# Decoder layer: biased attention, selective state scan and routed expert feed-forward

A Trainium2 kernel in raw Bass, and a series of changes to it. Each change is traced through the code, then its result is given.

The kernel runs one decoder layer over 4 batches of 256 tokens, with a separate instruction stream per engine and explicit semaphores between them. In the main loop over batches and 8 head groups, the tensor engine computes scores, weighted values and the scan's row broadcasts. The scalar engine takes exponentials and copies PSUM out, while the vector engine takes maxima, writes `dBu` into PSUM bank 4 and runs the scan. From this loop up to `route(BATCH - 1)`, transposes and small products share bank 7 (banks 7, 0 and 1 at the end) as numbered fills counted by `tail_pe` and `tail_dve`. After routing, 11 slots of 128 rows go through the experts, with gate products in banks 0 and 1 and up products in banks 2 and 3; `keep_warm` matmuls, whose results nobody uses, fill the tensor engine's pauses.

## The inputs

The reference program's inputs, by name, type and shape:

~~~text
x: float32 [4, 256, 256]
ctx_1024: float32 [4, 256, 128]
L0_attn_wq: float32 [256, 256]
L0_attn_wk: float32 [256, 256]
L0_attn_wv: float32 [256, 256]
L0_attn_wo: float32 [256, 256]
L0_attn_rel_pos: float32 [127, 8]
L0_xattn_in_proj_w: float32 [256, 128]
L0_xattn_conv_w: float32 [256, 1, 4]
L0_xattn_conv_b: float32 [256]
L0_xattn_x_proj_w: float32 [40, 256]
L0_xattn_dt_proj_w: float32 [256, 8]
L0_xattn_dt_proj_b: float32 [256]
L0_xattn_A_log: float32 [256, 16]
L0_xattn_D: float32 [256]
L0_ffn_Wr: float32 [256, 4]
L0_ffn_br: float32 [4]
L0_ffn_Wg: float32 [4, 256, 1024]
L0_ffn_Wu: float32 [4, 256, 1024]
L0_ffn_Wd: float32 [4, 1024, 256]
~~~

## The kernel

This version passes the check below. Parts that the changes do not touch are left out, as marked.

~~~python
from contextlib import ExitStack
import concourse.bass as bass
from concourse import mybir
F32 = mybir.dt.float32
BF16 = mybir.dt.bfloat16
F16 = mybir.dt.float16
I32 = mybir.dt.int32
U32 = mybir.dt.uint32
ALU = mybir.AluOpType
ACT = mybir.ActivationFunctionType
AX = mybir.AxisListType
P = 128
BATCH, SEQ, DM = 4, 256, 256
TOK = BATCH * SEQ
TT = TOK // P
KT = DM // P
HEADS, DH = 32, 8
HALF = 512
DC = 128
STATES, TAPS, RANK = 16, 4, 8
PAD = TAPS - 1
PB = PAD + SEQ
TABLE = 127
ROWS = 6 * DH
QUADS = HEADS // 4
VW = DH + 1
SPREAD = 2 * SEQ - 1
QB = P // 2
EXPERTS, DFF = 4, 1024
FT = DFF // P
SLOTS = TT + EXPERTS - 1
EPS = 1e-5
KEEP_WARM = 60
LOG1P = [0.99999994, -0.499994934, 0.333190948, -0.24842976, 0.191059828, -0.136631951, 0.0782253519,
         -0.0295048691, 0.00523260189]
RSQRT_SEED = 0x5F3759DF
FAR = 2048
def decoder_layer(nc, x, ctx_in, wq, wk, wv, wo, rel_pos, in_proj_w, conv_w, conv_b, x_proj_w, dt_proj_w,
                  dt_proj_b, A_log, D, Wr, br, Wg, Wu, Wd, out):
    with ExitStack() as stack:
        def sb(name, shape, dt=F32):
            return stack.enter_context(nc.sbuf_tensor(name, shape, dt))
        def sem(name):
            return stack.enter_context(nc.semaphore(name))
        def dram(name, shape, dt):
            return nc.dram_tensor(name, shape, dt, kind="Internal").ap()
        diag_d = dram("diag_d", (1, SPREAD), F32)
        qp_d = [dram(f"qp{i}_d", (DM, TOK), BF16) for i in range(3)]
        kp_d = [dram(f"kp{i}_d", (DM, TOK), BF16) for i in range(3)]
        x2_d = dram("x2_d", (TOK, DM), F32)
        xres = sb("xres", [P, TT, DM])
        identf = sb("identf", [P, P])
        flip = sb("flip", [P, P], F16)
        woT = sb("woT", [P, KT, DM])
        vaug = sb("vaug", [P, TT, HEADS, VW])
        flip2 = sb("flip2", [P, QB], F16)
        hank_hi = sb("hank_hi", [P, KT, SEQ], F16)
        hank2 = sb("hank2", [P, SEQ // QB, SEQ], F16)
        yT = sb("yT", [P, KT, TOK])
        wr_s = sb("wr_s", [P, KT, EXPERTS])
        br_s = sb("br_s", [P, EXPERTS])
        stats = sb("stats", [P, TT, 6])
        mv = sb("mv", [P, TT, 2])
        rstd = sb("rstd", [P, TT])
        nwt = sb("nwt", [P, TT])
        veps = sb("veps", [P, TT])
        ARENA = 41 * 1024
        arena = sb("arena", [P, ARENA])
        top = [0]
        def carve(cols, *shape, dt=F32, rows=P):
            a = arena[0:rows, top[0]:top[0] + cols]
            top[0] += cols
            assert top[0] <= ARENA, top[0]
            if dt != F32:
                a = a.bitcast(dt)
            if len(shape) == 2:
                a = a.rearrange("p (a b) -> p a b", a=shape[0])
            if len(shape) == 3:
                a = a.rearrange("p (a b c) -> p a b c", a=shape[0], b=shape[1])
            return a
        stacks = [carve(HEADS // 2 * SEQ // 2, HEADS // 2, SEQ, dt=BF16) for _ in range(4)]
        qst, kst = stacks[0::2], stacks[1::2]
        stacks_top = top[0]
        prob = [carve(4 * SEQ) for _ in range(4)]
        ctxS = [carve(QUADS * SEQ, QUADS, SEQ) for _ in range(2)]
        ctxn = carve(DM)
        ctxnT = carve(KT * P)
        negm = [carve(2 * HEADS, 2, HEADS) for _ in range(2)]
        negmT = [carve(SEQ // 2, dt=BF16, rows=HEADS // 2) for _ in range(2)]
        rcp = carve(16)
        acol = carve(KT * STATES, KT, STATES)
        lg = carve(TT * EXPERTS, TT, EXPERTS)
        weights_at = stacks_top + 4096 + 4096 + 1024
        assert top[0] <= weights_at
        top[0] = weights_at
        wg_s = carve(EXPERTS * KT * DFF)
        wu_s = carve(EXPERTS * KT * DFF)
        wd_s = carve(EXPERTS * FT * DM)
        weights_end = top[0]
        late_at = weights_at + (EXPERTS + 1) * KT * DFF
        top[0] = late_at
        dts = carve(KT * TOK, KT, TOK)
        dtu_at = top[0]
        dtu = carve(KT * TOK, KT, TOK)
        bc3 = carve(TOK, 2, TOK, dt=BF16, rows=96)
        sel = carve(STATES * P // 2, STATES, P, dt=BF16, rows=96)
        tiles_at = top[0]
        dA = [carve(HALF, KT, SEQ) for _ in range(4)]
        hst = [carve(HALF, KT, SEQ) for _ in range(4)]
        cs = [carve(SEQ) for _ in range(3)]
        gate_at = weights_end - 3 * KT * SEQ
        assert top[0] <= gate_at and gate_at >= weights_end - FT * DM
        top[0] = gate_at
# ... lines 114 to 196 left out
        assert top[0] <= weights_at
        rows_s = sb("rows_s", [P, SLOTS, DM])
        ps = stack.enter_context(nc.psum_tensor("ps", [P, 8, HALF], F32))
        dBu = ps[:, 4, :].rearrange("p (k l) -> p k l", k=KT)
        ld_ctx = sem("ld_ctx")
        ld_x = sem("ld_x")
        ld_w = sem("ld_w")
        ld_misc = sem("ld_misc")
        consts = sem("consts")
        pe_fill = sem("pe_fill")
        act_evac = sem("act_evac")
        dve_evac = sem("dve_evac")
        conv_done = sem("conv_done")
        conv_tanh = sem("conv_tanh")
        u_ready = sem("u_ready")
        split_ready = sem("split_ready")
        dbu_ready = sem("dbu_ready")
        row_order = sem("row_order")
        sp_exp = sem("sp_exp")
        hc_ready = sem("hc_ready")
        a_exp = sem("a_exp")
        dt_ready = sem("dt_ready")
        scan_in = sem("scan_in")
        bc_ready = sem("bc_ready")
        bc_taken = sem("bc_taken")
        da_ready = sem("da_ready")
        scanned = sem("scanned")
        y_added = sem("y_added")
        dve_mark = sem("dve_mark")
        dve_order = sem("dve_order")
        act_order = sem("act_order")
        pool_order = sem("pool_order")
        part_ready = [[sem(f"part_ready{n}{i}") for i in range(3)] for n in range(2)]
        part_out = [sem(f"part_out{i}") for i in range(3)]
        diag_ready = sem("diag_ready")
        diag_out = sem("diag_out")
        hank_in = sem("hank_in")
        hank_ready = sem("hank_ready")
        ones_rows = sem("ones_rows")
        stack_in = [[sem(f"stack_in{b}{h}") for h in range(2)] for b in range(2)]
        a_scores = sem("a_scores")
        a_max = sem("a_max")
        m_ready = [sem(f"m_ready{h}") for h in range(2)]
        m_in = [sem(f"m_in{h}") for h in range(2)]
        b_scores = sem("b_scores")
        p_ready = sem("p_ready")
        pv_done = sem("pv_done")
        pv_out = sem("pv_out")
        tail_pe = sem("tail_pe")
        tail_dve = sem("tail_dve")
        x1_ready = sem("x1_ready")
        sg_ready = sem("sg_ready")
        gated_ready = sem("gated_ready")
        x2_ready = sem("x2_ready")
        logit_dve = sem("logit_dve")
        gate_exp = sem("gate_exp")
        oh_ready = sem("oh_ready")
        count_pe = sem("count_pe")
        hot_ready = sem("hot_ready")
        idx_pe = sem("idx_pe")
        x2_out = sem("x2_out")
        idx_ready = sem("idx_ready")
        rows_in = [sem(f"rows_in{s}") for s in range(SLOTS)]
        xrow_ready = sem("xrow_ready")
        xt_pe = sem("xt_pe")
        w_in = sem("w_in")
        xcur_ready = sem("xcur_ready")
        gu_done = sem("gu_done")
        ge_ready = sem("ge_ready")
        h_ready = sem("h_ready")
        ht_pe = sem("ht_pe")
        ht_ready = sem("ht_ready")
        y_done = sem("y_done")
        z_ready = sem("z_ready")
        row_ready = sem("row_ready")
        out_done = sem("out_done")
        block = stack.enter_context(nc.Block())
        F_CTX, F_INW, F_DTW, F_XIN, F_XT, F_WT, F_Q, F_V, F_LOW, F_DT, F_K, F_B, F_C = \
            0, 2, 3, 4, 8, 12, 16, 20, 24, 26, 30, 34, 36
        FILLS = 38
        DVE_FILLS = [F_INW] + list(range(F_Q, F_V)) + list(range(F_K, F_B))
        N_CTX = 9 * 16
        def wait_evac(eng, j):
            if j in DVE_FILLS:
                eng.wait_ge(dve_evac, DVE_FILLS.index(j) + 1)
            else:
                eng.wait_ge(act_evac, j + 1 - sum(i < j for i in DVE_FILLS))
        A_UNITS = {slot: [] for slot in [(0, -2), (0, -1)] + [(b, qd) for b in range(BATCH) for qd in range(QUADS)]}
        for b in range(BATCH):
            for i in range(32):
                if b == 0:
                    slot = (0, (-2, -2, -1, 0, 1)[i // 8 if i < 16 else 2 + (i - 16) // 6])
                else:
                    slot = (b - 1, i // 4 if i < 16 else 4 + (i - 16) // 6)
                A_UNITS[slot].append((b, i // 2, i % 2))
        A_DONE, count = {}, 0
        for slot in A_UNITS:
# ... lines 294 to 297 left out
        def quarter(units, i):
            return units[len(units) * i // 4:len(units) * (i + 1) // 4]
        END_BANKS = (7, 0, 1)
        QKC = [(0, 0), (1, 0), (2, 0), (0, 1), (1, 1), (0, 2)]
        SCALE = float(DH) ** -0.5
# ... lines 303 to 340 left out
            def load_stack(b, hh):
                for c, (qi, ki) in enumerate(QKC):
                    lo = 64 * hh + DH * c
                    for st, src, i in ((qst, qp_d, qi), (kst, kp_d, ki)):
                        sp.dma_start(st[b % 2][lo:lo + DH, :, :],
                                     src[i][hh * P:(hh + 1) * P, b * SEQ:(b + 1) * SEQ]
                                     .rearrange("(h d) t -> d h t", d=DH)).then_inc(stack_in[b % 2][hh], 16)
            def send_max(b, hh):
                sp.wait_ge(m_ready[hh], b + 1)
                sp.dma_start(qst[b % 2][64 * hh + ROWS:64 * hh + ROWS + 1, :, :], negmT[hh]).then_inc(m_in[hh], 16)
# ... lines 351 to 359 left out
            def load_gate_up(dst, src, e):
                for k in range(KT):
                    sp.dma_start(dst[:, (e * KT + k) * DFF:(e * KT + k + 1) * DFF],
                                 src[e, k * P:(k + 1) * P, :]).then_inc(w_in, 16)
            early = [(wg_s, Wg, e) for e in range(EXPERTS)] + [(wu_s, Wu, 0)]
            def load_down(e):
                sp.dma_start(wd_s[:, e * FT * DM:(e + 1) * FT * DM].rearrange("p (k f) -> p k f", k=FT),
                             Wd[e].rearrange("(k p) f -> p k f", p=P)).then_inc(w_in, 16)
            def store_x2(b):
                sp.wait_ge(x2_ready, b + 1)
                sp.dma_start(x2_d.rearrange("(t p) c -> p t c", p=P)[:, 2 * b:2 * b + 2, :],
                             xres[:, 2 * b:2 * b + 2, :]).then_inc(x2_out, 16)
# ... lines 372 to 396 left out
        def _(pool):
            g = nc.gpsimd
            order = [0]
            def link(ins):
                order[0] += 1
                ins.then_inc(pool_order, 1)
                pool.wait_ge(pool_order, order[0])
# ... lines 404 to 462 left out
            for m in range(STATES * BATCH):
# ... lines 464 to 466 left out
                h = hst[m % 4]
                pool.wait_ge(scanned, m + 5)
                pool.wait_ge(bc_taken, m + 1)
                g.tensor_tensor(h, h, cs[m % 3].rearrange("p (o l) -> p o l", o=1).broadcast_to([P, KT, SEQ]),
# ... lines 471 to 476 left out
            def gather(s):
                g.indirect_dma_start(out=rows_s[:, s, :], out_offset=None, in_=x2_d,
                                     in_offset=bass.IndirectOffsetOnAxis(ap=idx[:, s:s + 1], axis=0),
                                     bounds_check=TOK - 1, oob_is_err=False).then_inc(rows_in[s], 16)
            def hand_row(s):
                pool.wait_ge(rows_in[s], 16)
                if s:
                    pool.wait_ge(xt_pe, s)
                g.tensor_copy(xrow, rows_s[:, s, :]).then_inc(xrow_ready, 1)
            def scatter(s):
                pool.wait_ge(row_ready, s + 2)
                g.indirect_dma_start(out=out.rearrange("b s d -> (b s) d"),
                                     out_offset=bass.IndirectOffsetOnAxis(ap=idx[:, s:s + 1], axis=0),
                                     in_=rows_s[:, s, :], in_offset=None,
                                     bounds_check=TOK - 1, oob_is_err=False).then_inc(out_done, 16)
# ... lines 492 to 508 left out
        def _(pe):
            mm = nc.tensor.matmul
            def begin(j):
                if j >= 8:
                    wait_evac(pe, j - 8)
                return j % 8
# ... lines 515 to 520 left out
            R = RANK + 2 * STATES
# ... lines 522 to 577 left out
                                  start=(k == 0), stop=(k == KT - 1))
                    last.then_inc(pe_fill, 1)
            project_u(F_LOW, xpD, RANK)
            wait_evac(pe, F_LOW + 1)
            for k in range(KT):
                for hf in range(2):
                    bank = begin(F_DT + 2 * k + hf)
                    mm(ps[:, bank, :], dtwT[:, k * P:(k + 1) * P], dtlow[:, hf * HALF:(hf + 1) * HALF],
                       start=True, stop=True).then_inc(pe_fill, 1)
            project_x(1, F_K)
            project_u(F_B, xpB, 96)
            project_u(F_C, xpC, 96)
            wait_evac(pe, F_K + 3)
            pe.wait_ge(hank_ready, 1)
            def keep_warm(count, bank=7):
                for _ in range(count):
                    mm(ps[:, bank, :], flip[:, :], hank_hi[:, :, :].rearrange("p q k -> p (q k)"), start=True,
                       stop=True)
            keep_warm(KEEP_WARM)
            wait_evac(pe, FILLS - 1)
            def spread(m):
                b, n = m // STATES, m % STATES
                if m:
                    pe.wait_ge(bc_taken, m)
                    pe.wait_ge(dbu_ready, m)
                if n == 0:
                    pe.wait_ge(split_ready, b + 1)
                for i in range(2):
                    last = mm(ps[:, 5, i * SEQ:(i + 1) * SEQ], sel[:, n, :],
                              bc3[:, i, b * SEQ:(b + 1) * SEQ], start=True, stop=True)
                last.then_inc(bc_ready, 1)
            pe.wait_ge(hank_ready, 1)
            def scores_a(b, pair, qt, n):
                bank = n % 2
                hh, h0 = pair // 8, 2 * pair % 16
                if n >= 2:
                    pe.wait_ge(a_max, n - 1)
                lo = 64 * hh
                for i in range(2):
                    mm(ps[:, bank, i * SEQ:(i + 1) * SEQ], qst[b % 2][lo:lo + ROWS, h0 + i, qt * P:(qt + 1) * P],
                       kst[b % 2][lo:lo + ROWS, h0 + i, :], start=(i == 0), stop=False, skip_group_check=True)
                mm(ps[:, bank, :].rearrange("p (h k) -> p h k", h=2), flip[:, :],
                   hank_hi[:, qt:qt + 1, :].broadcast_to([P, 2, SEQ]), start=False, stop=True,
                   skip_group_check=True).then_inc(a_scores, 1)
            def scores_b(b, qd, kt, pr):
                n = 4 * (QUADS * b + qd) + 2 * kt + pr
                if n >= 2:
                    pe.wait_ge(p_ready, n - 1)
                hh, h0 = qd // 4, 4 * qd % 16
                lo, hi = 64 * hh, 64 * hh + ROWS + 1
                bank = 2 + n % 2
                for i in range(2):
                    h = h0 + 2 * pr + i
                    mm(ps[:, bank, i * SEQ:(i + 1) * SEQ], kst[b % 2][lo:hi, h, kt * P:(kt + 1) * P],
                       qst[b % 2][lo:hi, h, :], start=(i == 0), stop=False, skip_group_check=True)
                view = ps[:, bank, :].rearrange("p (h q) -> p h q", h=2)
                for c in range(SEQ // QB):
                    last = mm(view[:, :, c * QB:(c + 1) * QB],
                              hank2[:, SEQ // QB - 1 - c, kt * P:(kt + 1) * P],
                              flip2[:, :].rearrange("p (o k) -> p o k", o=1).broadcast_to([P, 2, QB]),
                              start=False, stop=True, skip_group_check=True)
                last.then_inc(b_scores, 1)
            def weigh(b, qd):
                n = QUADS * b + qd
                pe.wait_ge(pv_out, n + 1)
                pe.wait_ge(p_ready, 4 * n + 4)
                for kt in range(KT):
                    for j in range(4):
                        last = mm(ps[32 * j:32 * j + VW, 6, 0:SEQ], vaug[:, 2 * b + kt, 4 * qd + j, :],
                                  prob[2 * (n % 2) + kt][:, j * SEQ:(j + 1) * SEQ],
                                  start=(kt == 0), stop=(kt == KT - 1), skip_group_check=True)
                last.then_inc(pv_done, 1)
            misc, ending = [0], [0]
            def misc_begin():
                if ending[0]:
                    ending[0] += 1
                    pe.wait_ge(tail_dve, misc[0] - (len(END_BANKS) - 1 if ending[0] > len(END_BANKS) else 0))
                elif misc[0]:
                    pe.wait_ge(tail_dve, misc[0])
                misc[0] += 1
            def bank():
                return END_BANKS[(ending[0] - 2) % len(END_BANKS)] if ending[0] else 7
            def all_out():
                pe.wait_ge(tail_dve, misc[0])
            def turn_max(b, hh):
                pe.wait_ge(a_max, A_DONE[b, hh])
                misc_begin()
                for qt in range(KT):
                    last = nc.tensor.transpose(ps[0:HEADS // 2, bank(), qt * P:(qt + 1) * P],
                                               negm[b % 2][:, qt, 16 * hh:16 * hh + 16], identf[:, :])
                last.then_inc(tail_pe, 1)
            def tail(b, step):
                qt, k = step // 4, step % 4
                if k < 2:
                    pe.wait_ge(pv_out, QUADS * (b + 1) + 1)
                else:
                    all_out()
                misc_begin()
                if k < 2:
                    for i in range(4):
                        last = nc.tensor.transpose(ps[:, bank(), i * P:(i + 1) * P],
                                                   ctxS[b % 2][:, 4 * k + i, qt * P:(qt + 1) * P], identf[:, :])
                elif k == 2:
                    for i in range(KT):
                        last = nc.tensor.transpose(ps[:, bank(), i * P:(i + 1) * P], ctx_rows(qt)[:, i * P:(i + 1) * P],
                                                   identf[:, :])
                else:
                    for i in range(KT):
                        last = mm(ps[:, bank(), 0:DM], ctx_cols(qt)[:, i * P:(i + 1) * P], woT[:, i, :], start=(i == 0),
                                  stop=(i == KT - 1))
                last.then_inc(tail_pe, 1)
            def ctx_rows(qt):
                return (prob[0] if qt and ending[0] else ctxn)[:, 0:DM]
            def ctx_cols(qt):
                return prob[0][:, DM:2 * DM] if qt and ending[0] else ctxnT
            def turn_back(b):
                pe.wait_ge(gated_ready, b + 1)
                misc_begin()
                for i in range(4):
                    lt, k = i // 2, i % 2
                    last = nc.tensor.transpose(ps[:, bank(), i * P:(i + 1) * P], gated[:, k, lt * P:(lt + 1) * P],
                                               identf[:, :])
                last.then_inc(tail_pe, 1)
            def turn_x2(b):
                pe.wait_ge(x2_ready, b + 1)
                misc_begin()
                for i in range(4):
                    k, lt = i // 2, i % 2
                    last = nc.tensor.transpose(ps[:, bank(), i * P:(i + 1) * P], xres[:, 2 * b + lt, k * P:(k + 1) * P],
                                               identf[:, :])
                last.then_inc(tail_pe, 1)
            def route(b):
                all_out()
                misc_begin()
                for lt in range(2):
                    for k in range(KT):
                        last = mm(ps[:, bank(), lt * EXPERTS:(lt + 1) * EXPERTS], x2T[:, k, lt * P:(lt + 1) * P],
                                  wr_s[:, k, :], start=(k == 0), stop=(k == KT - 1))
                last.then_inc(tail_pe, 1)
            pe.wait_ge(stack_in[0][0], 16 * 12)
            for unit in A_UNITS[0, -2]:
                scores_a(*unit)
                keep_warm(1)
            turn_max(0, 0)
            spread(0)
            pe.wait_ge(stack_in[0][1], 16 * 12)
            for unit in A_UNITS[0, -1]:
                scores_a(*unit)
            pe.wait_ge(tail_dve, 1)
            keep_warm(9)
            for b in range(BATCH):
                for qd in range(QUADS):
                    if qd % 4 == 0:
                        pe.wait_ge(m_in[qd // 4], 16 * (b + 1))
                    if qd in (0, 4) and b + 1 < BATCH:
                        pe.wait_ge(stack_in[(b + 1) % 2][qd // 4], 16 * 12 * ((b + 1) // 2 + 1))
                    for i in range(4):
                        m = 2 * (QUADS * b + qd) + i // 2 + 1
                        if i % 2 == 1 and m < STATES * BATCH:
                            spread(m)
                        for unit in quarter(A_UNITS[b, qd], i):
                            scores_a(*unit)
                        scores_b(b, qd, i // 2, i % 2)
                        if i == 1 and (b or qd):
                            weigh(b - (qd == 0), (qd - 1) % QUADS)
                        if b and 1 <= qd <= 4 and i % 2 == 1:
                            tail(b - 1, 2 * (qd - 1) + i // 2)
                        if b and (qd, i) == (6, 3):
                            turn_back(b - 1)
                        if (b, qd, i) == (0, 2, 3):
                            turn_max(0, 1)
                        if b + 1 < BATCH and (qd, i) in ((5, 1), (7, 1)):
                            turn_max(b + 1, qd // 7)
                        if b >= 2 and (qd, i) == (0, 3):
                            turn_x2(b - 2)
                        if b >= 2 and (qd, i) == (1, 2):
                            route(b - 2)
            weigh(BATCH - 1, QUADS - 1)
            ending[0] = 1
            for step in (0, 1, 4, 5):
                tail(BATCH - 1, step)
            turn_x2(BATCH - 2)
            for step in (2, 6, 3, 7):
                tail(BATCH - 1, step)
            route(BATCH - 2)
            pe.wait_ge(p_ready, 4 * QUADS * BATCH)
            keep_warm(16, 2)
            turn_back(BATCH - 1)
            keep_warm(16, 2)
            turn_x2(BATCH - 1)
            route(BATCH - 1)
            keep_warm(8, 2)
            pe.wait_ge(oh_ready, 1)
            pe.wait_ge(consts, 4)
            oh_cols = ohb.rearrange("p e t -> p (e t)")
            mm(ps[:, 5, 0:EXPERTS * TT], ltri, oh_cols, start=True, stop=True)
            mm(ps[:, 6, 0:EXPERTS * TT], ones_b, oh_cols, start=True, stop=True).then_inc(count_pe, 1)
            keep_warm(20, 4)
            for t in range(TT):
                pe.wait_ge(hot_ready, t + 1)
                for s in range(SLOTS):
                    last = mm(ps[:, 7, 4 * s:4 * s + 3], onehot[t][:, s * P:(s + 1) * P], tokg[:, t, 0:3],
                              start=(t == 0 and s == 0), stop=(t == TT - 1), skip_group_check=True)
            last.then_inc(idx_pe, 1)
            def turn_x(s):
                pe.wait_ge(xrow_ready, s + 1)
                pe.wait_ge(xcur_ready, s + 1)
                for k in range(KT):
                    last = nc.tensor.transpose(ps[:, 7, k * P:(k + 1) * P], xrow[:, k * P:(k + 1) * P],
                                               identf[:, :])
                last.then_inc(xt_pe, 1)
            def gate_up(s, e):
                pe.wait_ge(xcur_ready, s + 2)
                for w, b0 in ((wg_s, 0), (wu_s, 2)):
                    for fh in range(2):
                        for k in range(KT):
                            last = mm(ps[:, b0 + fh, :], xcur[:, k, :],
                                      w[:, bass.ds((e * KT + k) * DFF + fh * HALF, HALF)], start=(k == 0),
                                      stop=(k == KT - 1))
                last.then_inc(gu_done, 1)
            def turn_h(s):
                pe.wait_ge(h_ready, s + 1)
                for f in range(FT):
                    last = nc.tensor.transpose(ps[:, 4 + f // 4, (f % 4) * P:(f % 4 + 1) * P],
                                               hcur[:, f * P:(f + 1) * P], identf[:, :])
                last.then_inc(ht_pe, 1)
            def down(s, e):
                pe.wait_ge(ht_ready, s + 1)
                pe.wait_ge(z_ready, s + 1)
                for f in range(FT):
                    last = mm(ps[:, 6, 0:DM], hT[:, f, :], wd_s[:, bass.ds((e * FT + f) * DM, DM)], start=(f == 0),
                              stop=(f == FT - 1))
                last.then_inc(y_done, 1)
            def expert_of(s):
                return pe.value_load(e_int[0:1, bass.ds(s, 1)], min_val=0, max_val=EXPERTS - 1)
            keep_warm(16, 4)
            pe.wait_ge(idx_ready, 1)
            turn_x(0)
            pe.wait_ge(w_in, 16 * 20)
            gate_up(0, expert_of(0))
            turn_x(1)
            keep_warm(8, 4)
            turn_h(0)
            with pe.Fori(1, SLOTS - 1) as s:
                gate_up(s, expert_of(s))
                turn_x(s + 1)
                down(s - 1, expert_of(s - 1))
                turn_h(s)
            gate_up(SLOTS - 1, expert_of(SLOTS - 1))
            down(SLOTS - 2, expert_of(SLOTS - 2))
            turn_h(SLOTS - 1)
            down(SLOTS - 1, expert_of(SLOTS - 1))
        @block.scalar
        def _(act):
            A = nc.scalar.activation
            def filled(j):
                act.wait_ge(pe_fill, j + 1)
                return j % 8
            act.wait_ge(ld_ctx, N_CTX)
            A(acol, alog, ACT.Exp).then_inc(a_exp, 1)
            for j in range(2):
                bank = filled(F_CTX + j)
                A(ctxT[:, j * HALF:(j + 1) * HALF], ps[:, bank, :], ACT.Copy).then_inc(act_evac, 1)
            bank = filled(F_DTW)
            A(dtwT, ps[0:RANK, bank, 0:DM], ACT.Copy).then_inc(act_evac, 1)
            act.wait_ge(consts, 2)
            for k in range(KT):
                for hf in range(2):
                    bank = filled(F_XIN + 2 * k + hf)
                    A(xin[:, k, 2 * hf:2 * hf + 2, PAD:PB], ps[:, bank, :].rearrange("p (b l) -> p b l", b=2),
                      ACT.Copy).then_inc(act_evac, 1)
            for k in range(KT):
                for hf in range(2):
                    bank = filled(F_XT + 2 * k + hf)
                    A(xT[:, k, hf * HALF:(hf + 1) * HALF], ps[:, bank, :], ACT.Copy).then_inc(act_evac, 1)
            for w in range(4):
                bank = filled(F_WT + w)
                dst = wT[:, w * KT:(w + 1) * KT, :] if w < 3 else woT[:, :, :]
                A(dst.rearrange("p k o -> p (k o)"), ps[:, bank, :], ACT.Copy).then_inc(act_evac, 1)
            def first_parts(n, f, sc):
                for m in range(KT):
                    for hf in range(2):
                        bank = filled(f + 2 * m + hf)
                        A(parts[n][0][:, m, hf * HALF:(hf + 1) * HALF], ps[:, bank, :], ACT.Copy,
                          scale=sc).then_inc(part_ready[n][0], 1)
            def second_part(n):
                act.wait_ge(dve_evac, 1 + 4 * (n + 1))
                A(parts[n][1], rest[n], ACT.Copy).then_inc(part_ready[n][1], 1)
# ... lines 866 to 895 left out
            def decay(m):
                b, n = m // STATES, m % STATES
                act.wait_ge(scanned, m + 1 if m >= 4 else 4)
                for k in range(KT):
                    A(dA[m % 4][:, k, 1:SEQ], dts[:, k, b * SEQ + 1:(b + 1) * SEQ], ACT.Exp,
                      scale=acol[:, k, n:n + 1]).then_inc(da_ready, 1)
# ... lines 902 to 904 left out
            def take_bc(m):
                act.wait_ge(bc_ready, m + 1)
                if m >= 3:
                    act.wait_ge(hc_ready, m - 2)
                A(cs[m % 3], ps[:, 5, SEQ:2 * SEQ], ACT.Copy).then_inc(bc_taken, 1)
            def copy_context(n):
                act.wait_ge(pv_done, n + 1)
                if n >= 2 * QUADS and n % QUADS == 0:
                    act.wait_ge(x1_ready, n // QUADS - 1)
                A(ctxS[n // QUADS % 2][:, n % QUADS, :], ps[:, 6, 0:SEQ], ACT.Copy).then_inc(pv_out, 1)
            def squash(b):
                act.wait_ge(x1_ready, b + 1)
                A(sg, xres[:, 2 * b:2 * b + 2, :], ACT.Tanh, scale=0.5).then_inc(sg_ready, 1)
            take_bc(0)
            for n in range(4 * QUADS * BATCH):
# ... lines 920 to 923 left out
                A(prob[2 * (slot % 2) + kt][:, pr * HALF:(pr + 1) * HALF], ps[:, 2 + n % 2, :],
                  ACT.Exp).then_inc(p_ready, 1)
                if n % 2 == 0 and n // 2 + 1 < STATES * BATCH:
                    take_bc(n // 2 + 1)
# ... lines 928 to 939 left out
            def take_x(s):
                act.wait_ge(xt_pe, s + 1)
                act.wait_ge(gu_done, s + 1)
                A(xcur.rearrange("p k t -> p (k t)"), ps[:, 7, 0:DM], ACT.Copy).then_inc(xcur_ready, 1)
            def silu_gate(s):
                act.wait_ge(gu_done, s + 2)
                A(ge, ps[:, 0:2, :].rearrange("p b c -> p (b c)"), ACT.Silu).then_inc(ge_ready, 1)
            def put_hT(s):
                act.wait_ge(ht_pe, s + 1)
                A(hT.rearrange("p f t -> p (f t)"), ps[:, 4:6, :].rearrange("p b c -> p (b c)"),
                  ACT.Copy).then_inc(ht_ready, 1)
# ... lines 951 to 963 left out
        def _(dve):
            v = nc.vector
            order = [0]
            def link(ins):
                order[0] += 1
                ins.then_inc(dve_order, 1)
                dve.wait_ge(dve_order, order[0])
            R = RANK + 2 * STATES
# ... lines 972 to 1012 left out
            def third_part(n):
                dve.wait_ge(part_ready[n][1], 1)
                v.tensor_tensor(parts[n][2], rest[n], parts[n][1], ALU.subtract).then_inc(part_ready[n][2], 1)
            for i in range(4):
                leave(0, i)
            dve.wait_ge(hank_in, 64)
            v.tensor_copy(hank_hi[:, :, :], hankel)
            link(v.tensor_copy(hank2[:, :, :], hankel2))
            link(v.tensor_tensor(hank2[QB:P, :, :], hankel2[QB:P, :, :], hank2[QB:P, :, :], ALU.subtract))
            dve.sem_inc(hank_ready, 1)
            def maxima(b, pair, qt, n):
                dve.wait_ge(a_scores, n + 1)
                v.tensor_reduce(negm[b % 2][:, qt, 2 * pair:2 * pair + 2],
                                ps[:, n % 2, :].rearrange("p (h k) -> p h k", h=2), axis=AX.X,
                                op=ALU.max).then_inc(a_max, 1)
            third_part(0)
            dve.wait_ge(a_exp, 1)
            v.tensor_scalar_mul(acol, acol, -1.0)
            wait_evac(dve, F_DT + 3)
            units = list(A_UNITS[0, -2])
            for k in range(KT):
                dve.wait_ge(sp_exp, k + 1)
                link(v.tensor_scalar_mul(tb[:, k, :], spt[:, k, :], LOG1P[-1]))
                for step, c in enumerate(LOG1P[-2::-1]):
                    v.scalar_tensor_tensor(out=tb[:, k, :], in0=tb[:, k, :], scalar=c, in1=spt[:, k, :],
                                           op0=ALU.add, op1=ALU.mult).then_inc(dve_order, 1)
                    order[0] += 1
                    if k == 0 and 1 <= step <= 4:
                        leave(1, step - 1)
                    if (k, step) == (0, 6):
                        third_part(1)
                    if k == 1 and step >= 5:
                        for _ in range(2):
                            maxima(*units.pop(0))
                    dve.wait_ge(dve_order, order[0])
                link(v.tensor_tensor(dts[:, k, :], dts[:, k, :], tb[:, k, :], ALU.add))
            dve.wait_ge(pe_fill, FILLS)
            dve.sem_inc(dt_ready, 1)
            link(v.tensor_tensor(dtu[:, :, 0:SEQ], dts[:, :, 0:SEQ], u[:, :, 0:SEQ], ALU.mult))
            for i in range(4):
                v.memset(dA[i][:, :, 0:1], 0.0).then_inc(scanned, 1)
            wait_evac(dve, F_B)
            link(v.memset(ps[:, 6, :], 0.0))
            dve.sem_inc(pv_out, 1)
            dve.sem_inc(scan_in, 1)
            def inject(m):
                b = m // STATES
                dve.wait_ge(bc_taken, m + 1)
                if m % STATES == 0:
                    dve.wait_ge(split_ready, b + 1)
                dve.wait_ge(scanned, m + 4)
                v.tensor_tensor(dBu, dtu[:, :, b * SEQ:(b + 1) * SEQ],
                                ps[:, 5, 0:SEQ].rearrange("p (o l) -> p o l", o=1).broadcast_to([P, KT, SEQ]),
                                ALU.mult).then_inc(dbu_ready, 1)
            def scan(m):
                flat = "p k l -> p (k l)"
                dve.wait_ge(dbu_ready, m + 1)
                dve.wait_ge(da_ready, 2 * m + 2)
                if m >= 4:
                    dve.wait_ge(y_added, m - 3)
                v.tensor_tensor_scan(out=hst[m % 4].rearrange(flat), data0=dA[m % 4].rearrange(flat),
                                     data1=dBu.rearrange(flat), initial=0.0, op0=ALU.mult,
                                     op1=ALU.add).then_inc(scanned, 1)
            misc, ending = [0], [0]
            def misc_filled():
                if ending[0]:
                    ending[0] += 1
                misc[0] += 1
                dve.wait_ge(tail_pe, misc[0])
            def bank():
                return END_BANKS[(ending[0] - 2) % len(END_BANKS)] if ending[0] else 7
            def ctx_rows(qt):
                return (prob[0] if qt and ending[0] else ctxn)[:, 0:DM]
            def ctx_cols(qt):
                return prob[0][:, DM:2 * DM] if qt and ending[0] else ctxnT
            def put_max(b, hh):
                misc_filled()
                if b:
                    dve.wait_ge(m_in[hh], 16 * b)
                link(v.tensor_scalar_mul(negmT[hh], ps[0:HEADS // 2, bank(), 0:SEQ], -1.0))
                dve.sem_inc(m_ready[hh], 1)
                dve.sem_inc(tail_dve, 1)
            def tail(b, step):
                qt, k = step // 4, step % 4
                misc_filled()
                if k < 2:
                    dve.wait_ge(tail_dve, misc[0] - 1)
                    quad = ps[:, bank(), :].rearrange("p (h c) -> p h c", c=32)
                    link(v.reciprocal(rcp.rearrange("p (h o) -> p h o", o=1), quad[:, :, DH:VW]))
                    v.tensor_tensor(ctx_rows(qt)[:, k * P:(k + 1) * P].rearrange("p (h d) -> p h d", d=DH),
                                    quad[:, :, 0:DH],
                                    rcp.rearrange("p (h o) -> p h o", o=1).broadcast_to([P, 16, DH]),
                                    ALU.mult).then_inc(tail_dve, 1)
                elif k == 2:
                    v.tensor_copy(ctx_cols(qt), ps[:, bank(), 0:DM]).then_inc(tail_dve, 1)
                else:
                    t = 2 * b + qt
                    v.tensor_tensor(xres[:, t, :], xres[:, t, :], ps[:, bank(), 0:DM], ALU.add).then_inc(tail_dve, 1)
                    dve.wait_ge(tail_dve, misc[0])
                    link(v.bn_stats(stats[:, t, :], xres[:, t, :]))
                    link(v.bn_aggr(mv[:, t, :], stats[:, t, :]))
# ... lines 1114 to 1120 left out
            def newton(b):
                two = slice(2 * b, 2 * b + 2)
                vb, rb, wb = veps[:, two], rstd[:, two], nwt[:, two]
                link(v.tensor_tensor(wb, rb, rb, ALU.mult))
                link(v.tensor_tensor(wb, wb, vb, ALU.mult))
                link(v.scalar_tensor_tensor(out=rb, in0=wb, scalar=1.5, in1=rb, op0=ALU.add, op1=ALU.mult))
            def centre(b, ready):
                for t in (2 * b, 2 * b + 1):
                    link(v.tensor_scalar(xres[:, t, :], xres[:, t, :], mv[:, t, 0:1], rstd[:, t:t + 1],
                                         ALU.subtract, ALU.mult))
                dve.sem_inc(ready, 1)
            def normalise(b, ready):
                seed(b)
                for _ in range(3):
                    newton(b)
                centre(b, ready)
# ... lines 1137 to 1152 left out
            def put_x2(b):
                misc_filled()
                v.tensor_copy(x2T.rearrange("p k t -> p (k t)"), ps[:, bank(), :]).then_inc(tail_dve, 1)
            def put_logits(b):
                misc_filled()
                v.tensor_tensor(lg[:, 2 * b:2 * b + 2, :],
                                ps[:, bank(), 0:2 * EXPERTS].rearrange("p (t e) -> p t e", e=EXPERTS),
                                br_s[:, :].rearrange("p (o e) -> p o e", o=1).broadcast_to([P, 2, EXPERTS]),
                                ALU.add).then_inc(tail_dve, 1)
# ... lines 1162 to 1261 left out
            def make_h(s):
                dve.wait_ge(ge_ready, s + 1)
                v.tensor_tensor(hcur, ge, ps[:, 2:4, :].rearrange("p b c -> p (b c)"), ALU.mult).then_inc(h_ready, 1)
# ... lines 1265 to 1267 left out
                def step(ins):
                    at[0] = at[0] + 1
                    ins.then_inc(row_order, 1)
                    dve.wait_ge(row_order, at[0])
# ... lines 1272 to 1292 left out
            ROW_STEPS = 13
# ... lines 1294 to 1298 left out
_INS = ["x", "ctx_1024", "L0_attn_wq", "L0_attn_wk", "L0_attn_wv", "L0_attn_wo", "L0_attn_rel_pos",
# ... lines 1300 to 1302 left out
def kernel(**inputs):
# ... lines 1304 to 1308 left out
    for name in _INS:
        a = _np.ascontiguousarray(inputs[name])
        arrays[f"in_{name}"] = a
        args.append(nc.dram_tensor(f"in_{name}", a.shape, mybir.dt.from_np(a.dtype), kind="ExternalInput").ap())
    args.append(nc.dram_tensor("out_0", (BATCH, SEQ, DM), F32, kind="ExternalOutput").ap())
# ... lines 1314 to 1317 left out
~~~

## The check

Each version is built for the chip and then run in the instruction-level simulator with its race detector on. The run must end, and the outputs must be finite and agree with the reference within bounds. A version can fail by a data race (a PSUM bank conflict among them), a semaphore race, a deadlock, NaN or inf, wrong values, a read of memory that it has not written, or a refusal by the build. The simulator fills memory that was never written with NaN and refuses most reads of bytes that still belong to an earlier tile.

## Change 1, to the kernel above

~~~diff
--- before.py
+++ after.py
@@ -810,7 +810,7 @@
                 last.then_inc(y_done, 1)
             def expert_of(s):
                 return pe.value_load(e_int[0:1, bass.ds(s, 1)], min_val=0, max_val=EXPERTS - 1)
-            keep_warm(16, 4)
+            keep_warm(16, 2)
             pe.wait_ge(idx_ready, 1)
             turn_x(0)
             pe.wait_ge(w_in, 16 * 20)
~~~

The change sends the sixteen `keep_warm` matmuls issued just before the wait on `idx_ready` to PSUM bank 2 in place of bank 4. Two things are to be checked: whether every read of bank 2 by another engine, such as the `Exp` into `prob`, has finished before these matmuls write it, and whether `gate_up(0, ...)` overwrites bank 2 in full before `make_h(0)` reads it.

The `Exp` into `prob` reads `ps[:, 2 + n % 2, :]` for `n` from 0 to 127 and adds one to `p_ready` each time. The tensor engine passes `pe.wait_ge(p_ready, 4 * QUADS * BATCH)`, which is 128, before `turn_back(BATCH - 1)`, and the sixteen matmuls stand later on that queue. In between, the fills of the ending use banks 7, 0 and 1, the counts banks 5 and 6, and the indices bank 7. The bank's next reader is `make_h(0)`, so no read of bank 2 is open.

In `gate_up(0, ...)` the pass with `wu_s` has `b0` = 2. Its matmul with `fh` = 0 and `k` = 0 has `start=(k == 0)` and covers all 512 columns of `ps[:, 2, :]` on 128 partitions, so it overwrites; `k` = 1 adds. The Trainium skill's TensorE page says matmuls start and complete in program order, so the sixteen are done first. `make_h(0)` waits for `ge_ready`, raised by `silu_gate(0)` behind the `gu_done` of `gate_up(0, ...)`. What it reads of bank 2 is the up product.

Verdict: it passes the check.

Result: the version passed the check.

## Change 2, to the kernel above

~~~diff
--- before.py
+++ after.py
@@ -772,7 +772,7 @@
             oh_cols = ohb.rearrange("p e t -> p (e t)")
             mm(ps[:, 5, 0:EXPERTS * TT], ltri, oh_cols, start=True, stop=True)
             mm(ps[:, 6, 0:EXPERTS * TT], ones_b, oh_cols, start=True, stop=True).then_inc(count_pe, 1)
-            keep_warm(20, 4)
+            keep_warm(20, 2)
             for t in range(TT):
                 pe.wait_ge(hot_ready, t + 1)
                 for s in range(SLOTS):
~~~

The change sends the twenty `keep_warm` matmuls issued after the `count_pe` increment to PSUM bank 2 in place of bank 4. Two things are to be checked: whether the scalar engine's last `Exp` read of bank 2, counted by `p_ready`, is over before they write, and whether nothing they leave in bank 2 survives the first matmuls of `gate_up(0, ...)` there.

The `Exp` into `prob` takes `ps[:, 2 + n % 2, :]` and adds one to `p_ready` for each of `range(4 * QUADS * BATCH)`, that is 128 increments. `pe.wait_ge(p_ready, 4 * QUADS * BATCH)` asks for all 128, and it stands before `turn_back(BATCH - 1)`, ahead of the twenty. Between that wait and the twenty, the only tensor engine matmuls that write bank 2 are those of `keep_warm`, while `turn_back`, `turn_x2` and `route` use `END_BANKS`, which are 7, 0 and 1. The last read of bank 2 by that `Exp` is therefore complete.

After the twenty come the index matmuls in bank 7, `keep_warm(16, 4)`, `turn_x(0)` in bank 7, and then `gate_up(0, ...)`. Its `wu_s` pass writes `ps[:, b0 + fh, :]` with `b0` = 2: at `fh` = 0 the `k` = 0 matmul has `start=True` over all 512 columns and 128 partitions, and `k` = 1 accumulates on it. Tensor engine matmuls complete in program order, so this overwrite lands after the twenty. `keep_warm(8, 4)`, which follows, still writes bank 4, so `make_h(0)` finds the up product whole.

Verdict: it passes the check.

Result: the version passed the check.

## Change 3, to the kernel above

~~~diff
--- before.py
+++ after.py
@@ -1060,7 +1060,6 @@
                 dve.wait_ge(bc_taken, m + 1)
                 if m % STATES == 0:
                     dve.wait_ge(split_ready, b + 1)
-                dve.wait_ge(scanned, m + 4)
                 v.tensor_tensor(dBu, dtu[:, :, b * SEQ:(b + 1) * SEQ],
                                 ps[:, 5, 0:SEQ].rearrange("p (o l) -> p o l", o=1).broadcast_to([P, KT, SEQ]),
                                 ALU.mult).then_inc(dbu_ready, 1)
~~~

The change removes from `inject` the vector engine's wait for `scanned` to reach `m + 4`, which stood before the multiply that writes `dBu`. Two things are to be checked: whether `inject(0)` writes `dBu` only after the `F_C` fill of that bank has been evacuated, and whether each later `inject(m)` is ordered after `scan(m - 1)` has finished reading `dBu`.

`F_C` is fill 36, and 36 % 8 is bank 4, the bank of `dBu`. Of the 38 fills 9 are in `DVE_FILLS`, so `wait_evac(pe, FILLS - 1)` asks `act_evac` for 29, every scalar evacuation. `spread(0)` follows it, then `take_bc(0)`, and `inject(0)` waits for that `bc_taken`. The first write is ordered without the removed line.

`dBu` is a single buffer: `inject(m)` writes it and `scan(m)` reads it as `data1`. `scanned` gets 4 from the memsets and one per scan, so `m + 4` meant that `scan(m - 1)` had finished. Take `m` = 3. What is left is `bc_taken` at 4. `take_bc(3)` needs `bc_ready` at 4 and `hc_ready` at 1; `spread(3)` needs `bc_taken` and `dbu_ready` at 3, and the latter is `inject(2)`. None is an increment made by `scan(2)`.

In the printed lines only queue order then puts `inject(3)` behind `scan(2)`. The Trainium skill's VectorE page says the drain after an op is no data-visibility fence and that an op not held starts earlier. The write to `dBu` races with the scan's read.

Verdict: it fails with a data race.

Result: the version failed with a data race.

~~~text
RaceCondition: Single-core race (core 0)
WRITE(ps) without proper synchronization with prior op READ(ps) which is DVE instruction #106, but this WRITE is only synchronized with DVE instructions through #105.
Prior Instruction I-5307 : DVE TensorScalarPtr wait:S[da_ready]>=6 out=[dt.float32@arena_set+36864:[[41984, 128], [1, 512]]] in=[dt.float32@arena_set+34816:[[41984, 128], [1, 512]], 0, dt.float32@ps_set+2048:[[4096, 128], [1, 512]]] op0=AluOpType.mult reverse0=False op1=AluOpType.add reverse1=False apply_transpose=False is_tensor_scalar_addr=False is_scalar_tensor_tensor=True is_tensor_tensor_scan=True negate_second_output=False  update:S[scanned]++1
[cut]
~~~
